# A change to a kernel

A Trainium2 kernel in raw Bass. Each change is traced through the code before it is run; then its result is given, and at the end why.

## The inputs

From the reference program:

~~~python
kernel_name = 'mk_decoder_preln_d1_seqx_r8_5eba38'
~~~

The reference program's inputs, by name, type and shape:

~~~text
x: float32 [2, 256, 512]
ctx_4096: float32 [2, 512, 512]
L0_attn_norm_w: float32 [512]
L0_attn_in_proj_w: float32 [18560, 512]
L0_attn_conv_w: float32 [10240, 4]
L0_attn_conv_b: float32 [10240]
L0_attn_dt_bias: float32 [128]
L0_attn_A_log: float32 [128]
L0_attn_Dp: float32 [128]
L0_attn_gnorm_w: float32 [8192]
L0_attn_out_proj_w: float32 [512, 8192]
L0_xattn_x1_scale: float32 [1]
L0_xattn_x1_zp: float32 [1]
L0_xattn_x2_scale: float32 [1]
L0_xattn_x2_zp: float32 [1]
L0_ffn_W: float32 [512, 512]
L0_ffn_b: float32 [512]
L0_ffn_A: float32 [512, 32]
L0_ffn_Bmat: float32 [32, 512]
L0_ffn_LiMEs: float32 [8, 32]
~~~

## The kernel

This version passes the check below. Parts that the changes do not touch are left out, as marked.

~~~python
import concourse.bass as bass
from concourse import mybir
from contextlib import ExitStack
D = 512
B, S = 2, 256
T = B * S
P = 128
TT = T // P
KT = D // P
HEADS, HD, GROUPS = 128, 64, 8
INNER = HEADS * HD
PAIRS = INNER // P
PPG = PAIRS // GROUPS
TAPS = 4
W_IN = 2 * KT * P
W_ALL = W_IN + D
N_PAR = 8
W_ROW = W_ALL + N_PAR
BC_W = 2 * KT * P
BC_ROW = BC_W + 2 * (TAPS + 1)
CTX = 512
EXPERTS, RANK = 8, 32
GATE = RANK + EXPERTS
MJ = S + P
EPS, EPS_RMS, EPS_G = 1e-5, 1e-5, 1e-5
CENTRE = 128.0
ROUND = 1.5 * 2.0 ** 23
OUT_SCALE = 16.0 / RANK
WARM_UP = 40
NEVER = -3.0e38
def late(count):
    return not isinstance(count, int) or count > 0
def build(nc, x_d, ctx_d, wdt_d, dtpar_d, normw_d, wmain_d, wbc_d, quant_d, wffn_d, ffnb_d,
          gate_d, bmat_d, limes_d, limest_d, out_d):
    f32, f32r, bf16 = mybir.dt.float32, mybir.dt.float32r, mybir.dt.bfloat16
    ALU, ACT, AX = mybir.AluOpType, mybir.ActivationFunctionType, mybir.AxisListType
    ds = bass.ds
    with ExitStack() as ctx:
        def sb(name, shape, dt=f32):
            return ctx.enter_context(nc.sbuf_tensor(name, shape, dt))
        def sem(name):
            return ctx.enter_context(nc.semaphore(name))
        cs_dram = nc.dram_tensor("cs_rows", [HEADS, T], f32).ap()
# ... lines 44 to 122 left out
        def ctxq(n):
            return ctx_raw[:, n - 1, :].bitcast(bf16)[:, 0:D] if n else ctx_first[:]
        def wffn(k, lower):
            if k < 2:
                return (wbc_lo if lower else wbc_hi)[:, k * D:(k + 1) * D]
            return (wffn_lo if lower else wffn_hi)[:, (k - 2) * D:(k - 1) * D]
        ps_out = ctx.enter_context(nc.psum_tensor("ps_out", [P, TT, D], f32))
        ps_h = ctx.enter_context(nc.psum_tensor("ps_h", [P, T], f32))
        ps_z = ctx.enter_context(nc.psum_tensor("ps_z", [P, T], f32))
        ps_y = ctx.enter_context(nc.psum_tensor("ps_y", [P, T], f32))
        ps_t = ctx.enter_context(nc.psum_tensor("ps_t", [P, T], f32))
# ... lines 134 to 146 left out
        dve_conv, dve_convbc, dve_hiddt = sem("dve_conv"), sem("dve_convbc"), sem("dve_hiddt")
# ... lines 148 to 152 left out
        pool_sq, pool_rstd = sem("pool_sq"), sem("pool_rstd")
# ... lines 154 to 163 left out
        def slots(eng, slot):
            for k in range(PPG):
                slot(eng, k, 0, k, True, False)
            with eng.Fori(1, GROUPS - 1) as g:
                for k in range(PPG):
                    slot(eng, PPG * g + k, g, k, False, False)
            for k in range(PPG):
                slot(eng, PPG * (GROUPS - 1) + k, GROUPS - 1, k, False, True)
        block = ctx.enter_context(nc.Block())
        @block.sync
        def _(eng):
# ... lines 175 to 191 left out
            def slot(eng, s, g, k, first, last):
                r = k % 4
                if not (first and k < 2):
                    if late(s - 3):
                        eng.wait_ge(dve_ylo, s - 3)
# ... lines 197 to 222 left out
        def _(eng):
# ... lines 224 to 240 left out
            def split_in(r4, r2):
                eng.tensor_scalar(win_hi[:, r2, :], w_raw[:, r4, 0:W_IN], 1.0, 0.0, ALU.mult,
                                  ALU.add).then_inc(pool_win, 1)
            def split_out(r4):
                eng.tensor_scalar(wout_hi[:, r4, :], w_raw[:, r4, W_IN:W_ALL], 1.0, 0.0,
                                  ALU.mult, ALU.add).then_inc(pool_wout, 1)
            def lower_in(r4, r2, n):
                eng.wait_ge(pool_win, n)
                eng.tensor_tensor(win_lo[:, r2, :], w_raw[:, r4, 0:W_IN], win_hi[:, r2, :].bitcast(f32),
                                  ALU.subtract).then_inc(low_win, 1)
            def lower_out(r4, n):
                eng.wait_ge(pool_wout, n)
                eng.tensor_tensor(wout_lo[:, r4, :], w_raw[:, r4, W_IN:W_ALL], wout_hi[:, r4, :].bitcast(f32),
                                  ALU.subtract).then_inc(low_wout, 1)
            def lower_bc(n):
                eng.wait_ge(pool_wbc, n)
                eng.tensor_tensor(wbc_lo[:], bc_raw[:, 0:BC_W], wbc_hi[:].bitcast(f32),
                                  ALU.subtract).then_inc(low_wbc, 1)
# ... lines 259 to 270 left out
            def own_sums(s, r2):
                eng.tensor_copy(cs_own[:, r2], cs_tok[:, :, ds(2 * s, 2)]).then_inc(pool_own, 1)
            never = eng.to_reg(NEVER)
            def select(r2):
                blocks = csx[:, r2].rearrange("p b h m -> p (b h) m")
                for to, at in ((0, 0), (S, P)):
                    eng.affine_select(out=blocks[:, :, to:to + P], in_=blocks[:, :, at:at + P],
                                      compare_op=ALU.is_ge, fill=never, base=0, pattern=[[0, 2 * B], [1, P]],
                                      channel_multiplier=-1).then_inc(pool_sel, 1)
# ... lines 280 to 283 left out
            def slot(eng, s, g, k, first, last):
                r2, r4 = k % 2, k % 4
                n4 = (k + 1) % 4
                if not (last and k == PPG - 1):
                    eng.wait_ge(w_in[n4], 16 * (2 * g + (k + 1) // 4 + 1))
                    if first and 0 < k < 3:
# ... lines 290 to 292 left out
                if k == 4:
                    eng.wait_ge(bc_in, 16 * (g + 2))
                    eng.wait_ge(pe_bc, 2 * g + 2)
                if not (last and k == PPG - 1):
                    if late(s):
                        eng.wait_ge(act_exp, s)
                    own_sums(s + 1, 1 - r2)
                if not (last and k == PPG - 1):
                    split_in(n4, (k + 1) % 2)
                    split_out(n4)
# ... lines 303 to 309 left out
                sum_squares(s, g, k, first)
                if k == 1 and not first:
                    eng.wait_ge(dve_ms, g)
                    eng.tensor_tensor(rstd[:], ms[:], half_neg[:], ALU.pow).then_inc(pool_rstd, 1)
            def sum_squares(s, g, k, first):
                if k == 1 or (first and k == 0):
                    return
                eng.wait_ge(act_sq, s)
                if k == 2:
                    if late(g):
                        eng.wait_ge(pe_ss, g)
                    eng.tensor_tensor(sqacc[:], sq[:, 0, :], sq[:, 1, :], ALU.add).then_inc(pool_sq, 1)
                else:
                    eng.wait_ge(pool_sq, (PPG - 1) * g + k - 2 if k else (PPG - 1) * (g - 1) + PPG - 2)
                    eng.tensor_tensor(sqacc[:], sqacc[:], sq[:, (k - 1) % 2, :], ALU.add).then_inc(pool_sq, 1)
# ... lines 325 to 329 left out
            def root(r, t):
                eng.wait_ge(ln_var, TT * r + t + 1)
                eng.tensor_tensor(lnr[:, r, t:t + 1], lnv[:, r, t:t + 1], half_neg[:, 0:1],
                                  ALU.pow).then_inc(ln_root, 1)
            def shift(t):
                eng.wait_ge(c_sum, 2)
                eng.wait_ge(r_add, t + 1)
                eng.tensor_tensor(qscaled[:, t, :], qscaled[:, t, :], ctxsum[:, t // 2, :], ALU.add).then_inc(x_shift, 1)
            def add_bias(t):
                eng.wait_ge(ffn_in, 64)
                eng.wait_ge(ln_out, TT + t + 1)
                eng.tensor_tensor(acc[:, t, :], acc[:, t, :], biasb[:], ALU.add).then_inc(bias_add, 1)
# ... lines 342 to 361 left out
        def _(eng):
# ... lines 363 to 371 left out
            def tap_bc(which, g, bank, out):
                base = BC_W + which * (TAPS + 1)
                eng.wait_ge(pe_bc, 2 * g + which + 1)
                if late(2 * g):
                    eng.wait_ge(act_bc, 2 * g + which)
                eng.activation(out, bank[:], ACT.Identity, bias=bc_raw[:, base + TAPS:base + TAPS + 1],
                               scale=bc_raw[:, base + TAPS - 1:base + TAPS]).then_inc(act_tapbc, 1)
            def silu_bc(which, g, src):
                eng.wait_ge(dve_convbc, 6 * g + 3 * which + 3)
                if late(2 * g):
                    eng.wait_ge(pe_cb, 2 * g)
                eng.activation(bcT[:, which, :], src, ACT.Silu).then_inc(act_bc, 1)
            def tap(s, g, k):
                r4 = k % 4
                eng.wait_ge(pe_hid, s + 1)
                eng.wait_ge(w_in[r4], 16 * (2 * g + k // 4 + 1))
                if late(s):
                    eng.wait_ge(act_hid, s)
                eng.activation(conv[:], ps_h[:], ACT.Identity, bias=w_raw[:, r4, W_ALL + 4:W_ALL + 5],
                               scale=w_raw[:, r4, W_ALL + 3:W_ALL + 4]).then_inc(act_tap, 1)
# ... lines 392 to 397 left out
            def slot(eng, s, g, k, first, last):
# ... lines 399 to 410 left out
                if k == 0:
                    tap_bc(1, g, ps_z, conv_bc[:])
                    silu_bc(1, g, conv_bc[:])
                if k == PPG - 1 and not last:
                    tap_bc(0, g + 1, ps_z, conv_bc[:])
                    silu_bc(0, g + 1, conv_bc[:])
# ... lines 417 to 419 left out
                finish_y(s, g, k, first)
                if not (last and k == PPG - 1):
                    decays(s + 1, k + 1)
                if first:
# ... lines 424 to 426 left out
            def decays(s, k):
                r2 = k % 2
                eng.wait_ge(pool_own, s + 1)
                eng.wait_ge(pool_sel, 2 * s + 2)
                if late(s - 1):
                    eng.wait_ge(pe_y, s - 1)
                for b in range(B):
                    for h in range(2):
                        for t, lo, n in ((2 * b, 0, S), (2 * b + 1, S, P)):
                            done = eng.activation(decay[:, r2, b, h, lo:lo + n], csx[:, r2, b, h, lo:lo + n],
                                                  ACT.Exp, bias=cs_own[:, r2, t, h:h + 1])
                done.then_inc(act_exp, 1)
            def hidden(s, k):
                eng.wait_ge(dve_conv, 3 * s + 3)
                if late(s - 1):
                    eng.wait_ge(dve_v, s - 1)
                eng.activation(hidT[:, k % 2, :], conv[:], ACT.Silu).then_inc(act_hid, 1)
            def gates(s, k):
                eng.wait_ge(pe_gate, s + 1)
                if late(s - 1):
                    eng.wait_ge(dve_yg, s - 1)
                eng.activation(gate[:, k % 2, :], ps_z[:], ACT.Silu).then_inc(act_gate, 1)
            def scale_context(k):
                if k == 0:
                    eng.wait_ge(ctx_in, 16)
                    eng.wait_ge(dve_half, 6)
                eng.activation(ctx_raw[:, k, :], ctx_raw[:, k, :], ACT.Identity, bias=qpar[:, 3:4],
                               scale=qinv[:, 1:2]).then_inc(act_ctx, 1)
            def finish_y(s, g, k, first):
                q2, q4 = (k - 1) % 2, (k - 1) % 4
                eng.wait_ge(dve_yg, s)
                if late(s - 2):
                    eng.wait_ge(pe_out, s - 2)
                eng.activation(y_hi[:, q2, :], yg[:, q2, :], ACT.Copy,
                               scale=w_raw[:, q4, W_ALL + 6:W_ALL + 7]).then_inc(act_yhi, 1)
                if not (first and k < 3):
                    gs, ks = (g, k - 3) if k >= 3 else (g - 1, k - 3 + PPG)
                    eng.wait_ge(pool_sq, (PPG - 1) * gs + max(ks, 1))
                eng.activation(sq[:, q2, :], yg[:, q2, :], ACT.Square).then_inc(act_sq, 1)
# ... lines 466 to 469 left out
            def column_sums(b):
                eng.wait_ge(c_mm, b + 1)
                eng.wait_ge(act_exp, PAIRS)
                eng.activation(ctxsum[:, b, :], work[2 + b][:], ACT.Identity, bias=qcon[:, 3:4],
                               scale=qcon[:, 0:1]).then_inc(c_sum, 1)
            def shifted(t):
                eng.wait_ge(x_mm, t + 1)
                eng.activation(rowsum[:, t:t + 1], ps_out[:, t, D // 2:D // 2 + 1], ACT.Copy,
                               scale=qcon[:, 1:2]).then_inc(r_sum, 1)
                eng.wait_ge(r_sum, t + 1)
                eng.wait_ge(q_round, t + 1)
                eng.activation(qscaled[:, t, :], work[t][:], ACT.Identity, bias=rowsum[:, t:t + 1]).then_inc(r_add, 1)
            def scaled(t):
                eng.wait_ge(ln_out, t + 1)
                eng.wait_ge(act_exp, PAIRS)
                eng.activation(qscaled[:, t, :], normed[:, t, :], ACT.Identity, bias=qpar[:, 1:2],
                               scale=qinv[:, 0:1]).then_inc(q_scaled, 1)
            def q_turned(t):
                eng.wait_ge(q_tr, t + 1)
                eng.wait_ge(dve_v, PAIRS)
                eng.activation(qT[:, t, :], ps_out[:, t, :].bitcast(bf16)[:, 0:D], ACT.Copy).then_inc(q_copy, 1)
            def n_upper(t):
                eng.wait_ge(n_tr, t + 1)
                eng.activation(xT_hi[:, t, :], ps_out[:, t, :], ACT.Copy).then_inc(n_hi, 1)
# ... lines 494 to 514 left out
            def gate_copy(t):
                eng.wait_ge(g_mm, t + 1)
                eng.activation(zh[:, t * P:(t + 1) * P], ps_out[0:GATE, t, 0:P], ACT.Copy).then_inc(g_copy, 1)
# ... lines 518 to 533 left out
        def _(eng):
            n_pre = [0]
            def pre(ins):
                n_pre[0] += 1
                ins.then_inc(pre_dve, 1)
# ... lines 539 to 577 left out
            def convolve(out, src, w, done, count):
                src_b = src.rearrange("p (b t) -> p b t", b=B)
                out_b = out.rearrange("p (b t) -> p b t", b=B)
                for n, back in enumerate((1, 2, 3)):
                    if n:
                        eng.wait_ge(done, count + n)
                    eng.scalar_tensor_tensor(out=out_b[:, :, back:], in0=src_b[:, :, 0:S - back],
                                             scalar=w[:, TAPS - 1 - back:TAPS - back], in1=out_b[:, :, back:],
                                             op0=ALU.mult, op1=ALU.add).then_inc(done, 1)
            def conv_group(which, g, bank, out):
                base = BC_W + which * (TAPS + 1)
                eng.wait_ge(act_tapbc, 2 * g + which + 1)
                convolve(out, bank[:], bc_raw[:, base:base + TAPS], dve_convbc, 6 * g + 3 * which)
# ... lines 591 to 604 left out
            def slot(eng, s, g, k, first, last):
                r2 = k % 2
                if not (first and k == 0):
                    scale_hidden(s, k)
                if k == 2 and not first:
                    add_group(g - 1)
                if k == PPG - 1 and not last:
                    conv_group(0, g + 1, ps_z, conv_bc[:])
                if k == 0:
# ... lines 614 to 616 left out
                if k == 0:
# ... lines 618 to 622 left out
                    eng.tensor_tensor(cbm[:, 0, :], ps_t[:, 0:MJ], causal[:], ALU.mult).then_inc(dve_cb, 1)
                if not (first and k == 0):
                    conv_hidden(s, k)
                if k == 1 and not first:
                    mean_squares(g - 1)
                if first and k == 1:
                    eng.wait_ge(pre_pool, 11 + TT)
                if not (first and k == 0):
                    combine(s, k)
                eng.wait_ge(act_exp, s + 1)
                if k == 0:
                    eng.wait_ge(dve_cb, 2 * g + 2)
                eng.tensor_tensor(decay[:, r2], decay[:, r2], cbm[:].unsqueeze(2).broadcast_to([P, B, 2, MJ]),
                                  ALU.mult).then_inc(dve_m, 1)
                if not (first and k == 0):
                    lower_y(s, k)
                if first and k == 0:
# ... lines 640 to 644 left out
            def conv_hidden(s, k):
                eng.wait_ge(act_tap, s + 1)
                convolve(conv[:], ps_h[:], w_raw[:, k % 4, W_ALL:W_ALL + TAPS], dve_conv, 3 * s)
            def constants():
                eng.wait_ge(qpar_in, 16)
                for n in range(2):
                    eng.reciprocal(qinv[:, n:n + 1], qpar[:, 2 * n:2 * n + 1]).then_inc(dve_half, 1)
                    eng.tensor_scalar(qcon[:, n:n + 1], qpar[:, 2 * n + 1:2 * n + 2], -1.0, CENTRE, ALU.mult,
                                      ALU.add).then_inc(dve_half, 1)
                eng.tensor_tensor(qcon[:, 2:3], qpar[:, 0:1], qpar[:, 2:3], ALU.mult).then_inc(dve_half, 1)
                eng.wait_ge(dve_half, 5)
                eng.tensor_scalar(qcon[:, 3:4], qcon[:, 0:1], qcon[:, 1:2], float(CTX), ALU.mult,
                                  ALU.mult).then_inc(dve_half, 1)
            def quantise_context(k):
                x = ctx_raw[:, k, :]
                eng.wait_ge(act_ctx, k + 1)
                eng.tensor_scalar(x, x, 0.0, 255.0, ALU.max, ALU.min).then_inc(dve_ctx, 1)
                eng.wait_ge(dve_ctx, 2 * k + 1)
                eng.tensor_scalar(ctxq(k), x, ROUND, -(ROUND + CENTRE), ALU.add, ALU.add).then_inc(dve_ctx, 1)
            def scale_hidden(s, k):
                q2 = (k - 1) % 2
                eng.wait_ge(pe_tr, s)
                if late(s - 2):
                    eng.wait_ge(pe_y, s - 2)
                own = dt_tok[:, :, ds(2 * (s - 1), 2)].unsqueeze(3).broadcast_to([P, TT, 2, HD])
                eng.tensor_tensor(hid_dt[:, q2].rearrange("p t (h c) -> p t h c", h=2),
                                  ps_t[:].rearrange("p (t h c) -> p t h c", t=TT, h=2), own,
                                  ALU.mult).then_inc(dve_hiddt, 1)
# ... lines 673 to 685 left out
            def lower_y(s, k):
                q2, q4 = (k - 1) % 2, (k - 1) % 4
                eng.wait_ge(act_yhi, s)
                eng.scalar_tensor_tensor(out=y_lo[:, q2, :], in0=yg[:, q2, :],
                                         scalar=w_raw[:, q4, W_ALL + 6:W_ALL + 7],
                                         in1=y_hi[:, q2, :].bitcast(f32), op0=ALU.mult,
                                         op1=ALU.subtract).then_inc(dve_ylo, 1)
            def mean_squares(g):
                eng.wait_ge(pe_ss, g + 1)
                eng.tensor_scalar(ms[:], ps_t[:, 0:TT], 1.0 / (INNER // GROUPS), EPS_G, ALU.mult,
                                  ALU.add).then_inc(dve_ms, 1)
            def add_group(g):
                eng.wait_ge(pool_rstd, g + 1)
                eng.wait_ge(pe_out, PPG * (g + 1))
                for t in range(TT):
                    add_tile(t)
            def add_tile(t):
                eng.scalar_tensor_tensor(out=acc[:, t, :], in0=ps_out[:, t, :], scalar=rstd[:, t:t + 1],
                                         in1=acc[:, t, :], op0=ALU.mult, op1=ALU.add).then_inc(dve_acc, 1)
            slots(eng, slot)
            scale_hidden(PAIRS, 0)
            combine(PAIRS, 0)
            lower_y(PAIRS, 0)
            eng.wait_ge(pe_ss, GROUPS)
            eng.tensor_reduce(ms[:], ps_t[:, 0:2 * TT].rearrange("p (n t) -> p t n", t=TT), AX.X, ALU.add).then_inc(dve_half, 1)
            eng.wait_ge(dve_half, 7)
            eng.tensor_scalar(ms[:], ms[:], 1.0 / (INNER // GROUPS), EPS_G, ALU.mult, ALU.add).then_inc(dve_ms, 1)
            eng.tensor_reduce(odd[:], ident[:].rearrange("p (n two) -> p n two", two=2)[:, :, 1], AX.X,
                              ALU.add).then_inc(dve_half, 1)
            eng.wait_ge(pool_rstd, GROUPS)
            eng.wait_ge(pe_out, PAIRS)
            def variance(r, t):
                eng.bn_stats(stats[:, t, :], acc[:, t, :]).then_inc(ln_step, 1)
                eng.wait_ge(ln_step, 2 * (TT * r + t) + 1)
                eng.bn_aggr(mv[:, t, :], stats[:, t, :]).then_inc(ln_step, 1)
                eng.wait_ge(ln_step, 2 * (TT * r + t) + 2)
                eng.tensor_scalar(lnv[:, r, t:t + 1], mv[:, t, 1:2], EPS, None, ALU.add).then_inc(ln_var, 1)
            def norm(r, t):
                eng.wait_ge(ln_root, TT * r + t + 1)
                if r:
                    eng.wait_ge(q_scaled, t + 1)
                eng.tensor_scalar(normed[:, t, :], acc[:, t, :], mv[:, t, 0:1], lnr[:, r, t:t + 1],
                                  ALU.subtract, ALU.mult).then_inc(ln_out, 1)
            def last_group(t):
                add_tile(t)
                eng.wait_ge(dve_acc, TT * (GROUPS - 1) + t + 1)
                variance(0, t)
            def quantise(t):
                eng.wait_ge(q_scaled, t + 1)
                eng.tensor_scalar(qscaled[:, t, :], qscaled[:, t, :], 0.0, 255.0, ALU.max, ALU.min).then_inc(q_step, 1)
                eng.wait_ge(q_step, t + 1)
                eng.tensor_scalar(qround[:, t, :], qscaled[:, t, :], ROUND, -(ROUND + CENTRE), ALU.add,
                                  ALU.add).then_inc(q_round, 1)
            def cross(t):
                eng.wait_ge(x_shift, t + 1)
                eng.scalar_tensor_tensor(out=acc[:, t, :], in0=qscaled[:, t, :], scalar=qcon[:, 2:3],
                                         in1=acc[:, t, :], op0=ALU.mult, op1=ALU.add).then_inc(x_add, 1)
                eng.wait_ge(x_add, t + 1)
                variance(1, t)
            def n_lower(t):
                eng.wait_ge(n_hi, t + 1)
                eng.tensor_tensor(xT_lo[:, t, :], ps_out[:, t, :], xT_hi[:, t, :].bitcast(f32),
                                  ALU.subtract).then_inc(n_lo, 1)
            last_group(0)
            last_group(1)
            norm(0, 0)
            last_group(2)
            norm(0, 1)
            quantise(0)
            last_group(3)
            norm(0, 2)
            quantise(1)
            norm(0, 3)
            quantise(2)
            quantise(3)
            cross(0)
            cross(1)
            norm(1, 0)
            cross(2)
            norm(1, 1)
            n_lower(0)
            cross(3)
            norm(1, 2)
            n_lower(1)
            norm(1, 3)
            n_lower(2)
            eng.wait_ge(bst_done, 1)
            eng.tensor_tensor(bst[RANK:2 * RANK, :], bmat, bst[0:RANK, :].bitcast(f32), ALU.subtract).then_inc(bstlo_done, 1)
            n_lower(3)
            n_mix = [0]
            def mix(ins):
                n_mix[0] += 1
                ins.then_inc(mix_dve, 1)
            def settle():
                eng.wait_ge(mix_dve, n_mix[0])
            hs, dl, lg, ex, pr, df, sg, wt, ab = (ffn_small[:, i] for i in range(9))
            wide = [P, TT, EXPERTS]
            eng.wait_ge(mix_pe, 1)
            eng.wait_ge(h_turned, 1)
            mix(eng.tensor_tensor(hs, ps_out[:, 2, 0:TT * EXPERTS].rearrange("p (t e) -> p t e", t=TT),
                                  biasb[:, 0:EXPERTS].unsqueeze(1).broadcast_to(wide), ALU.add))
            mix(eng.tensor_copy(dl, ps_out[:, 3, 0:TT * EXPERTS].rearrange("p (t e) -> p t e", t=TT)))
            settle()
            for n, src in enumerate((hs, dl)):
                mix(eng.scalar_tensor_tensor(out=(ab, wt)[n], in0=src, scalar=-1.0, in1=src, op0=ALU.mult, op1=ALU.max))
            settle()
            for n in range(2):
                mix(eng.tensor_reduce(ffn_one[:, 2, n:n + 1], (ab, wt)[n], AX.XY, ALU.max))
            settle()
            eng.wait_ge(dve_half, 8)
            mix(eng.tensor_scalar(ffn_one[:, 0, 0:2], ffn_one[:, 2, 0:2], odd[:], None, ALU.mult))
            assert n_mix[0] == MIX_ABS
            eng.wait_ge(mix_pool, 1)
            mix(eng.tensor_scalar(ffn_one[:, 3, 0:2], ffn_one[:, 1, 0:2], 1e-6, None, ALU.max))
            settle()
            mix(eng.reciprocal(ffn_one[:, 4, 0:2], ffn_one[:, 3, 0:2]))
            settle()
            mix(eng.tensor_scalar(hs, hs, ffn_one[:, 4, 0:1], 0.5, ALU.mult, ALU.mult))
            mix(eng.tensor_scalar(dl, dl, ffn_one[:, 4, 1:2], 0.5, ALU.mult, ALU.mult))
            settle()
            mix(eng.tensor_tensor(hs, hs, dl, ALU.add))
            settle()
            mix(eng.tensor_reduce(ffn_one[:, 5, :], hs, AX.X, ALU.max))
            settle()
            mix(eng.tensor_tensor(lg, hs, ffn_one[:, 5, :].unsqueeze(2).broadcast_to(wide), ALU.subtract))
            assert n_mix[0] == MIX_LOGITS
            eng.wait_ge(mix_act, 1)
            mix(eng.tensor_reduce(ffn_one[:, 6, :], ex, AX.X, ALU.add))
            settle()
            mix(eng.reciprocal(ffn_one[:, 7, :], ffn_one[:, 6, :]))
            settle()
            mix(eng.tensor_tensor(pr, ex, ffn_one[:, 7, :].unsqueeze(2).broadcast_to(wide), ALU.mult))
            settle()
            for t in range(TT):
                mix(eng.max(ab[:, t, :], pr[:, t, :]))
            settle()
            mix(eng.tensor_tensor(df, pr, ab[:, :, 1:2].broadcast_to(wide), ALU.subtract))
            assert n_mix[0] == MIX_THRESH
            eng.wait_ge(mix_act, 2)
            mix(eng.tensor_scalar(sg, sg, 1.0, None, ALU.add))
            settle()
            mix(eng.reciprocal(sg, sg))
            settle()
            mix(eng.tensor_tensor(wt, pr, sg, ALU.mult))
            settle()
            mix(eng.tensor_reduce(ffn_one[:, 5, :], wt, AX.X, ALU.add))
            settle()
            mix(eng.tensor_scalar(ffn_one[:, 5, :], ffn_one[:, 5, :], 1e-9, None, ALU.add))
            settle()
            mix(eng.reciprocal(ffn_one[:, 6, :], ffn_one[:, 5, :]))
            settle()
            mix(eng.tensor_tensor(wt, wt, ffn_one[:, 6, :].unsqueeze(2).broadcast_to(wide), ALU.mult))
            assert n_mix[0] == MIX_WT
            eng.wait_ge(mix_pe, 3)
            mix(eng.scalar_tensor_tensor(out=zp, in0=zh[0:RANK, :], scalar=OUT_SCALE, in1=ps_out[0:RANK, 0, :],
                                         op0=ALU.mult, op1=ALU.mult))
            assert n_mix[0] == MIX_ZP
            eng.wait_ge(mix_act, 4)
            mix(eng.tensor_tensor(zst[2 * RANK:3 * RANK, :], zp, zst[0:RANK, :].bitcast(f32), ALU.subtract))
            for t in range(TT):
                eng.wait_ge(d_mm, t + 1)
                eng.wait_ge(bias_add, t + 1)
                eng.tensor_tensor(acc[:, t, :], acc[:, t, :], work[t][:], ALU.add).then_inc(y_done, 1)
        @block.tensor
        def _(eng):
            mm = nc.tensor.matmul
            def tr(out, src, n=P):
                return nc.tensor.transpose(out, src, ident[:n, :n])
            def keep_up(bank, n):
                for _ in range(n):
                    mm(bank[:, 0:P], identb[:], identb[:], start=True, stop=True)
            eng.wait_ge(pre_pool, 9)
            keep_up(ps_t, WARM_UP)
            for t in range(TT):
                eng.wait_ge(pre_dve, DVE_H - TT + t + 1)
                for k in range(KT):
                    last = tr(ps_out[:, k, t * P:(t + 1) * P], hnorm[:, t, k * P:(k + 1) * P])
                    if t == TT - 1:
                        last.then_inc(pre_pe, 1)
            def project(out, w_hi, w_lo, done):
                n = 0
                for w, h in ((w_hi, hT_hi), (w_hi, hT_lo), (w_lo, hT_hi)):
                    for k in range(KT):
                        last = mm(out, w[:, k * P:(k + 1) * P], h[:, k, :], start=n == 0, stop=n == 3 * KT - 1)
                        n += 1
                last.then_inc(done, 1)
            for k in range(KT):
                eng.wait_ge(pre_act, 2 + k)
                mm(ps_h[:], wdt_hi[:, k * P:(k + 1) * P], hT_hi[:, k, :], start=k == 0, stop=False)
            eng.wait_ge(pre_dve, DVE_H)
            for k in range(KT):
                mm(ps_h[:], wdt_lo[:, k * P:(k + 1) * P], hT_hi[:, k, :], start=False, stop=False)
            for k in range(KT):
                eng.wait_ge(pre_dve, DVE_H + k + 1)
                last = mm(ps_h[:], wdt_hi[:, k * P:(k + 1) * P], hT_lo[:, k, :], start=False, stop=k == KT - 1)
            last.then_inc(pre_pe, 1)
            eng.wait_ge(low_wbc, 1)
            project(ps_z[:], wbc_hi[:, 0:KT * P], wbc_lo[:, 0:KT * P], pe_bc)
            def start_up():
                project(ps_y[:], wbc_hi[:, KT * P:], wbc_lo[:, KT * P:], pe_bc)
                eng.wait_ge(pre_dve, DVE_CS)
                for n, src in enumerate((dtT, csT)):
                    for t in range(TT):
                        last = tr(ps_out[:, n, t * P:(t + 1) * P], src[:, t * P:(t + 1) * P])
                    last.then_inc(pre_pe, 1)
                eng.wait_ge(dve_convbc, 3)
                project(ps_z[:], win_hi[:, 0, KT * P:], win_lo[:, 0, KT * P:], pe_gate)
            def slot(eng, s, g, k, first, last):
                r2 = k % 2
                eng.wait_ge(low_win, s + 1)
                if late(3 * s):
                    eng.wait_ge(dve_conv, 3 * s)
                if first and k == 0:
                    eng.wait_ge(pre_dve, DVE_V)
                project(ps_h[:], win_hi[:, r2, 0:KT * P], win_lo[:, r2, 0:KT * P], pe_hid)
                if first and k == 0:
                    start_up()
                if not (first and k == 0):
                    scan_heads(s, k)
                if k == 0:
                    eng.wait_ge(act_bc, 2 * g + 2)
                    if late(s):
                        eng.wait_ge(act_gate, s)
                    for b, bank in ((1, ps_y if first else ps_z), (0, ps_t)):
                        q = b * S
                        mm(bank[:, 0:S], bcT[:, 0, q:q + P], bcT[:, 1, q:q + S], start=True, stop=True)
                        mm(bank[:, S:MJ], bcT[:, 0, q + P:q + S], bcT[:, 1, q + P:q + S], start=True,
                           stop=True).then_inc(pe_cb, 1)
                if k == 1 and not first:
                    sum_channels(g - 1)
                if not (first and k == 0):
                    eng.wait_ge(act_gate, s)
                    if k == 0:
                        eng.wait_ge(dve_cb, 2 * g + 1)
                    if k == PPG - 1 and not last:
                        eng.wait_ge(dve_convbc, 6 * (g + 1) + 3)
                    project(ps_z[:], win_hi[:, r2, KT * P:], win_lo[:, r2, KT * P:], pe_gate)
                if not (first and k < 2):
                    project_out(s, g, k)
                eng.wait_ge(act_hid, s + 1)
                if k == 0:
                    eng.wait_ge(dve_cb, 2 * g + 2)
                if k == 1 and not first:
                    eng.wait_ge(dve_ms, g)
                for t in range(TT):
                    done = tr(ps_t[:, t * P:(t + 1) * P], hidT[:, r2, t * P:(t + 1) * P])
                done.then_inc(pe_tr, 1)
                if k >= PPG - 2 and not last:
                    which = k - (PPG - 2)
                    eng.wait_ge(low_wbc, g + 2)
                    eng.wait_ge(act_gate, s + 1)
                    project(ps_z[:], wbc_hi[:, which * KT * P:(which + 1) * KT * P],
                            wbc_lo[:, which * KT * P:(which + 1) * KT * P], pe_bc)
            def scan_heads(s, k):
                q2 = (k - 1) % 2
                eng.wait_ge(dve_hiddt, s)
                eng.wait_ge(dve_m, s)
                if late(s - 1):
                    eng.wait_ge(dve_v, s - 1)
                for b in range(B):
                    for src, lo, n in ((2 * b, 0, S), (2 * b + 1, S, P)):
                        for h in range(2):
                            done = mm(ps_y[h * HD:(h + 1) * HD, (b + 1) * S - n:(b + 1) * S],
                                      hid_dt[:, q2, src, h * HD:(h + 1) * HD], decay[:, q2, b, h, lo:lo + n],
                                      start=lo == 0, stop=lo > 0)
                done.then_inc(pe_y, 1)
            def project_out(s, g, k):
                pair, q2, q4 = (k - 2) % PPG, (k - 2) % 2, (k - 2) % 4
                eng.wait_ge(dve_ylo, s - 1)
                for t in range(TT):
                    if k == 2 and late(TT * g):
                        eng.wait_ge(dve_acc, TT * (g - 1) + t + 1)
                    for n, (y, w) in enumerate(((y_hi, wout_hi), (y_hi, wout_lo), (y_lo, wout_hi))):
                        done = mm(ps_out[:, t, :], y[:, q2, t * P:(t + 1) * P], w[:, q4, :],
                                  start=pair == 0 and n == 0, stop=pair == PPG - 1 and n == 2)
                done.then_inc(pe_out, 1)
            def sum_channels(g):
                eng.wait_ge(pool_sq, (PPG - 1) * (g + 1))
                for t in range(TT):
                    done = mm(ps_t[:, t:t + 1], sqacc[:, t * P:(t + 1) * P], ones[:], start=True, stop=True)
                done.then_inc(pe_ss, 1)
            slots(eng, slot)
            scan_heads(PAIRS, 0)
            project_out(PAIRS, GROUPS, 0)
            eng.wait_ge(pool_sq, (PPG - 1) * GROUPS - 1)
            eng.wait_ge(dve_hiddt, PAIRS)
            for t in range(TT):
                mm(ps_t[:, t:t + 1], sqacc[:, t * P:(t + 1) * P], ones[:], start=True, stop=True)
            eng.wait_ge(low_wout, PAIRS)
            project_out(PAIRS + 1, GROUPS, 1)
            eng.wait_ge(act_sq, PAIRS)
            for t in range(TT):
                done = mm(ps_t[:, TT + t:TT + t + 1], sq[:, (PAIRS - 1) % 2, t * P:(t + 1) * P], ones[:],
                          start=True, stop=True)
            done.then_inc(pe_ss, 1)
            eng.wait_ge(dve_ctx, 2 * PPG)
            eng.wait_ge(dve_v, PAIRS)
            eng.wait_ge(dve_ms, GROUPS)
            for b in range(B):
                for k in range(KT):
                    done = mm(work[2 + b][:], onesb[:], ctxq(b * KT + k), start=k == 0, stop=k == KT - 1)
                done.then_inc(c_mm, 1)
            def products(out, lower, upper, t, passes=(0, 1, 2)):
                for n in passes:
                    x, part = ((xT_hi, upper), (xT_hi, lower), (xT_lo, upper))[n]
                    for k in range(KT):
                        mm(out, x[:, t, k * P:(k + 1) * P], part(k), start=n == 0 and k == 0,
                           stop=n == 2 and k == KT - 1)
            def turn_rounded(t):
                eng.wait_ge(q_round, t + 1)
                eng.wait_ge(dve_acc, TT * (GROUPS - 1) + t + 1)
                bank = ps_out[:, t, :].bitcast(bf16)
                for k in range(KT):
                    done = nc.tensor.transpose(bank[:, k * P:(k + 1) * P], qround[:, t, k * P:(k + 1) * P], identb[:])
                done.then_inc(q_tr, 1)
            def cross(t):
                eng.wait_ge(q_copy, t + 1)
                for k in range(KT):
                    turned = qT[:, t, k * P:(k + 1) * P]
                    mm(work[t][:], turned, ctxq(t // 2 * KT + k), start=k == 0, stop=k == KT - 1)
                    done = mm(ps_out[:, t, D // 2:D // 2 + 1], turned, onesb[:, 0:1], start=k == 0, stop=k == KT - 1)
                done.then_inc(x_mm, 1)
            def turn_normed(t):
                eng.wait_ge(ln_out, TT + t + 1)
                for k in range(KT):
                    done = tr(ps_out[:, t, k * P:(k + 1) * P], normed[:, t, k * P:(k + 1) * P])
                done.then_inc(n_tr, 1)
            def gate_columns(t):
                eng.wait_ge(n_lo, t + 1)
                eng.wait_ge(gate_low, 1)
                n = 0
                for w, x in ((gate_hi, xT_hi), (gate_hi, xT_lo), (gate_lo, xT_hi)):
                    for k in range(KT):
                        done = mm(ps_out[0:GATE, t, 0:P], w[:, k, :], x[:, t, k * P:(k + 1) * P], start=n == 0,
                                  stop=n == 3 * KT - 1)
                        n += 1
                done.then_inc(g_mm, 1)
            def ffn(t, passes=(0, 1, 2)):
                eng.wait_ge(x_add, t + 1)
                eng.wait_ge(low_wbc, GROUPS + 2)
                products(work[t][:], lambda k: wffn(k, True), lambda k: wffn(k, False), t, passes)
            keep_up(work[0], 2 * WARM_UP)
            for t in range(TT):
                turn_rounded(t)
                if t >= 2:
                    eng.wait_ge(c_sum, t - 1)
                keep_up(work[t], WARM_UP // 5)
                cross(t)
            eng.wait_ge(r_add, 1)
            keep_up(work[0], WARM_UP // 3)
            turn_normed(0)
            keep_up(work[0], WARM_UP // 3)
            turn_normed(1)
            gate_columns(0)
            ffn(0, (0,))
            turn_normed(2)
            gate_columns(1)
            turn_normed(3)
            gate_columns(2)
            ffn(0, (1,))
            gate_columns(3)
            eng.wait_ge(g_copy, TT)
            for t in range(TT):
                done = nc.tensor.transpose(ps_out[:, 2, t * EXPERTS:(t + 1) * EXPERTS], zh[RANK:GATE, t * P:(t + 1) * P],
                                           ident[RANK:GATE, RANK:GATE])
            done.then_inc(h_turned, 1)
            for t in range(TT):
                done = mm(ps_out[:, 3, t * EXPERTS:(t + 1) * EXPERTS], zh[0:RANK, t * P:(t + 1) * P], limesT[:],
                          start=True, stop=True)
            done.then_inc(mix_pe, 1)
            ffn(0, (2,))
            ffn(1)
            ffn(2)
            ffn(3, (0,))
            eng.wait_ge(mix_dve, MIX_WT)
            for t in range(TT):
                done = tr(ps_out[0:EXPERTS, 1, t * P:(t + 1) * P], ffn_small[:, 7, t, :])
            done.then_inc(mix_pe, 1)
            eng.wait_ge(mix_act, 3)
            anchors = wT.rearrange("e (a two) -> e a two", two=2)[:, :, 1:2].broadcast_to([EXPERTS, T // 2, 2])
            mm(ps_out[0:RANK, 0, :], limes[:], anchors, start=True, stop=True).then_inc(mix_pe, 1)
            ffn(3, (1, 2))
            eng.wait_ge(mix_dve, MIX_ZP + 1)
            eng.wait_ge(mix_act, 5)
            eng.wait_ge(bstlo_done, 1)
            eng.wait_ge(bst_done, 2)
            for t in range(TT):
                mm(work[t][:], zst[:, t * P:(t + 1) * P], bst, start=False, stop=True,
                   skip_group_check=True).then_inc(d_mm, 1)
DVE_VAR = 2 * TT + 2
DVE_H = DVE_VAR + 1 + TT
DVE_HT = DVE_H + KT
DVE_R = DVE_HT + TT + 1
DVE_V = DVE_R + 1
DVE_ABS = DVE_V + 1
DVE_ONEP = DVE_ABS + 1
DVE_CS = DVE_ONEP + 4 + B
PE_DT = KT + 1
PE_TOK = PE_DT + 2
ACT_TOK = KT + 6
MIX_ABS = 7
MIX_LOGITS = MIX_ABS + 7
MIX_THRESH = MIX_LOGITS + 3 + TT + 1
MIX_WT = MIX_THRESH + 7
MIX_ZP = MIX_WT + 1
def lay_out(i):
    import numpy as np
    a = {k: np.asarray(x) for k, x in i.items()}
    def by_width(w):
        return w.T.reshape(KT, P, -1).transpose(1, 0, 2)
    win, conv_w, conv_b = a["L0_attn_in_proj_w"], a["L0_attn_conv_w"], a["L0_attn_conv_b"]
    gates, hidden = win[:INNER], win[INNER:2 * INNER]
    gn = GROUPS * P
    rows_b, rows_c = win[2 * INNER:2 * INNER + gn], win[2 * INNER + gn:2 * INNER + 2 * gn]
    rows_dt = win[2 * INNER + 2 * gn:]
    wout = a["L0_attn_out_proj_w"].T
    d_ch = np.repeat(a["L0_attn_Dp"], HD)
    gnorm = a["L0_attn_gnorm_w"]
    wmain = np.zeros((PAIRS, P, W_ROW), np.float32)
    for s in range(PAIRS):
        c = slice(s * P, (s + 1) * P)
        wmain[s, :, 0:KT * P] = by_width(hidden[c]).reshape(P, -1)
        wmain[s, :, KT * P:W_IN] = by_width(gates[c]).reshape(P, -1)
        wmain[s, :, W_IN:W_ALL] = wout[c]
        wmain[s, :, W_ALL:W_ALL + TAPS] = conv_w[c]
        wmain[s, :, W_ALL + 4] = conv_b[c]
        wmain[s, :, W_ALL + 5] = d_ch[c]
        wmain[s, :, W_ALL + 6] = gnorm[c]
    wbc = np.zeros((GROUPS, P, BC_ROW), np.float32)
    for g in range(GROUPS):
        c = slice(g * P, (g + 1) * P)
        for n, rows in enumerate((rows_b, rows_c)):
            at = BC_W + n * (TAPS + 1)
            cc = slice(INNER + n * gn + g * P, INNER + n * gn + (g + 1) * P)
            wbc[g, :, n * KT * P:(n + 1) * KT * P] = by_width(rows[c]).reshape(P, -1)
            wbc[g, :, at:at + TAPS] = conv_w[cc]
            wbc[g, :, at + TAPS] = conv_b[cc]
    return {
# ... lines 1124 to 1134 left out
def kernel(**inputs):
# ... lines 1136 to 1141 left out
    for name, a in lay_out(inputs).items():
        a = np.ascontiguousarray(a)
        arrays[f"in_{name}"] = a
        args.append(nc.dram_tensor(f"in_{name}", a.shape, mb.dt.from_np(a.dtype), kind="ExternalInput").ap())
    args.append(nc.dram_tensor("out_x", (B, S, D), mb.dt.float32, kind="ExternalOutput").ap())
# ... lines 1147 to 1150 left out
~~~

## The check

Each version is built for the chip and then run in the instruction-level simulator with its race detector on. The run must end, and the outputs must be finite and agree with the reference within bounds. A version can fail by a data race, a semaphore race, a deadlock, NaN or inf, wrong values, a read of memory that it has not written, or a refusal by the build. The simulator fills memory that was never written with NaN and refuses most reads of bytes that still belong to an earlier tile. The race detector takes semaphore waits and drains, with what follows from them, as order. Queue order serves between TensorE's matmuls and transposes, except in the row-tile case below; on another engine it does not order a compute instruction's write after an earlier compute instruction's read, whatever the distance. It also counts as data races, when nothing orders them, two engines on one PSUM bank and 32-partition quadrant, reads included; two matmuls from different row tiles of one tiling mode into one bank and quadrant; and two Pool instructions in which different Q7 cores both read or both write the same 16 partitions, the cores being counted from each operand's start partition. A wait on an engine's compute instruction covers its earlier compute instructions. Most reads of SBUF or PSUM bytes last written under another tensor's name are refused, padding included.

## Change 1, to the kernel above

~~~diff
--- before.py
+++ after.py
@@ -900,7 +900,7 @@
                 project(ps_h[:], win_hi[:, r2, 0:KT * P], win_lo[:, r2, 0:KT * P], pe_hid)
                 if first and k == 0:
                     start_up()
-                if not (first and k == 0):
+                if k == 0 and not first:
                     scan_heads(s, k)
                 if k == 0:
                     eng.wait_ge(act_bc, 2 * g + 2)
@@ -911,8 +911,6 @@
                         mm(bank[:, 0:S], bcT[:, 0, q:q + P], bcT[:, 1, q:q + S], start=True, stop=True)
                         mm(bank[:, S:MJ], bcT[:, 0, q + P:q + S], bcT[:, 1, q + P:q + S], start=True,
                            stop=True).then_inc(pe_cb, 1)
-                if k == 1 and not first:
-                    sum_channels(g - 1)
                 if not (first and k == 0):
                     eng.wait_ge(act_gate, s)
                     if k == 0:
@@ -920,6 +918,10 @@
                     if k == PPG - 1 and not last:
                         eng.wait_ge(dve_convbc, 6 * (g + 1) + 3)
                     project(ps_z[:], win_hi[:, r2, KT * P:], win_lo[:, r2, KT * P:], pe_gate)
+                if k > 0:
+                    scan_heads(s, k)
+                if k == 1 and not first:
+                    sum_channels(g - 1)
                 if not (first and k < 2):
                     project_out(s, g, k)
                 eng.wait_ge(act_hid, s + 1)
~~~

### Trace

1. The diff, hunk by hunk.
- Hunk 1: the early `scan_heads(s, k)` on TensorE now runs only for `k == 0 and not first`. It touches ps_y, hid_dt, decay and pe_y.
- Hunk 2: `sum_channels(g - 1)` leaves its place before the gate projection. It touches ps_t[:, 0:4], sqacc and pe_ss.
- Hunk 3: after the gate projection (ps_z, pe_gate) come `scan_heads` for `k > 0`, then `sum_channels` for k == 1 and not first.

2. Call counts. PPG = 8. Slot 0 has no scan; slots 1 to 7 take the late one; slot 8 (k=0, first false) the early one; slots 9 to 15 the late one. In the last group, slot 56 is early and 57 to 63 late, and `scan_heads(PAIRS, 0)` follows. Each slot s≥1 scans once, so pe_y is still s after slot s. pe_ss still reaches g at slot 8g+1.

3. Can the gate projection now overwrite ps_z too early, lacking the scan's waits on dve_m and dve_hiddt? Slot 1 waits `act_gate >= 1`, and gates(0) was the last ps_z reader. For s=8, order is unchanged and `dve_cb >= 2*g + 1` covers the product held in ps_z. Slot 9 waits act_gate 9. Slot 15 waits act_gate 15 and `dve_convbc >= 15`. The third convolution step follows act_tapbc and the reads of ps_z, so both readers are finished. Closed by `eng.wait_ge(act_gate, s)` and that convbc wait.

4. Does the convbc wait, now ahead of the scan, make a cycle at k=7 (s=7, g=0)? PE needs dve_convbc 9. VectorE's slot 7 runs scale_hidden (pe_tr 7, from PE slot 6), then conv_group(0, 1), before `combine`. That needs act_tapbc 3, from tap_bc(0, 1), needing pe_bc 3, issued at the end of PE slot 6. In the printed ACT order tap_bc precedes `finish_y(s, ...)`, the step needing dve_yg 7. The scan result of slot 7 is therefore not required. ACT lines 399-410 are left out; hidden(7) cannot precede tap_bc there, since it needs conv_hidden, which VectorE runs after conv_group.

5. Cycle through act_gate? PE slot s needs gates(s-1), which needs pe_gate s and dve_yg s-2. That yg count comes from VectorE slot s-2 by its numbering, after an earlier scan. PE slot s-1 supplies pe_gate s before its own scan. For s=2: pe_gate 2 comes from slot 1, and dve_yg is not waited for at all. No wait returns to pe_y s.

6. Cycle at k=1, s=9, g=1? VectorE mean_squares(0) waits pe_ss 1. PE must first pass the gate (act_gate 9) and the scan: dve_hiddt 9, dve_m 9, dve_v 8. scale_hidden(9) stands before mean_squares on VectorE, and the other two come from slot 8. sum_channels needs pool_sq 7, made in Pool slot 8 from act_sq 8, hence pe_y 8, the early scan. The chain ends.

7. ps_t hazards. sum_channels(0) overwrites columns transposed in slot 8, which scale_hidden(9) reads. The scan just before still waits `dve_hiddt >= s`. The later transposes wait `dve_ms >= g`. Pool refills sqacc at k=2 after `pe_ss >= g`. All order survives.

8. ps_y and scan operands. In slot 1, ps_y may still hold the first group's B·C product; dve_m 1 follows dve_cb 2 on VectorE, so it is read. Later overwrites wait `dve_v >= s - 1`. decays(s+1) writes decay parity (s+1)%2, the parity slot s scans, and waits pe_y s. scale_hidden(s) waits pe_y s-2 for its parity. Both name pe_y directly rather than borrowing pe_gate. Accumulation order inside scan_heads is unchanged, with head halves in separate column quadrants.

9. Did any consumer use pe_gate s+1 as proof of the scan? gates(s) writes gate parity s and waits dve_yg s-1. hidden(s) has dve_v s-1. Conversely pe_y now proves more than before. Pool's win buffers are read by the gate projection, whose readiness comes from `low_win >= s + 1`; their reuse waits lie partly in left-out slot lines, but the gate projection moved earlier relative to pe_y, so a pe_y based chain gets stronger and a pe_gate chain is unaffected.

10. project_out: still after the scan; it waits dve_ylo s-1, from the previous VectorE slot. finish_y(s) wants pe_out s-2, from PE slot s-1. VectorE add_group at k=2 wants pe_out 8g, given by slot 8g+1. No cycle. The PSUM page of the Trainium skill warns of two engines in one bank and quadrant; ps_z, ps_y and ps_t are each one full bank, and the guards above separate their engines.

11. Forecast: no fault found. The riskiest new access is the gate projection into ps_z at k=7 ahead of the scan; it closes with `eng.wait_ge(dve_convbc, 6 * (g + 1) + 3)`, whose producer needs nothing from the delayed scan. Residual doubt is the left-out waits in slot and combine. A pass is expected.

Verdict before the run: it passes the check (chance of passing: 89 in 100).

### Result

The version passed the check. It also gave the right result on a Trainium2 chip.

## Why change 1 passed

A near version failed with a data race:

~~~text
PsumBankConflict: PSUM bank conflict (core 0): PE WRITE(ps_t) and the earlier DVE READ(ps_t) both use PSUM bank 7, partitions 0-31, and nothing orders them: the earlier instruction is DVE instruction #136 and engine PE is only synchronized with DVE instructions through #133.
Prior Instruction I-2198 : DVE TensorTensor out=[dt.float32@hid_dt_set:[[1024, 128], [1, 512]]] in=[dt.float32@ps_t_set:[[512, 128], [1, 512]], dt.float32@dt_tok_set:R[DVE_tmp_2203][[512, 128], [128, 4], [1, 2], [0, 64]]] op=AluOpType.mult  update:S[dve_hiddt]++1
[cut]
~~~

From that version to this one:

~~~diff
--- before.py
+++ after.py
@@ -912,6 +912,4 @@
                         mm(bank[:, S:MJ], bcT[:, 0, q + P:q + S], bcT[:, 1, q + P:q + S], start=True,
                            stop=True).then_inc(pe_cb, 1)
-                if k == 1 and not first:
-                    sum_channels(g - 1)
                 if not (first and k == 0):
                     eng.wait_ge(act_gate, s)
@@ -923,4 +921,6 @@
                 if k > 0:
                     scan_heads(s, k)
+                if k == 1 and not first:
+                    sum_channels(g - 1)
                 if not (first and k < 2):
                     project_out(s, g, k)
~~~

The weakest place is bank ps_t in a slot with k == 1 and g > 0. Slot 8 leaves transposes in ps_t, and VectorE's `scale_hidden(9, 1)` reads them. `sum_channels(0)` then writes ps_t[:, 0:4], but its only wait is on `pool_sq`, which does not cover that read. The protection is borrowed: `scan_heads` begins with `eng.wait_ge(dve_hiddt, s)`, and the increment of `dve_hiddt` is on that very read. In the passing version `sum_channels` comes after `scan_heads`, so TensorE has already waited for dve_hiddt 9.

The near version delayed the scan behind the gate projection but left `sum_channels(g - 1)` before it. The message names PE WRITE(ps_t) against a DVE TensorTensor that reads ps_t and increments `dve_hiddt`, with PE synchronized only through DVE #133 while the read is #136. The write is likely `sum_channels(0)` in slot 9, since the message gives no id for it. The two hunks move just that call below the scan.

The rule that two engines on one bank and quadrant need an order comes from the check and the PSUM page; the message applies it. The kernel before the change had the same protection: in every slot after slot 0 its scan came right after the hidden projection, ahead of `sum_channels`.

The delayed scan adds no deadlock: gates(s - 1) and VectorE's k == 7 convolution need no result of scan s.

The trace in hindsight. The forecast was right. Step 7 decided it: "The scan just before still waits `dve_hiddt >= s`" is the exact order whose loss the near run reports. Step 11 ranked the ps_z projection as riskiest, while the near failure lies in ps_t. Step 5 is false in one phrase: "PE slot s-1 supplies pe_gate s before its own scan". When slot s-1 has k == 0 and is not first, as slot 8 does, the scan precedes the projection, and slot 0 has no scan; the chain ends all the same. Steps 4, 5 and 9 rest partly on left-out lines of slot and combine, and step 3 on the left-out lines for the ps_z product. The simulator pass settles those doubts for the check, and the chip run gave right values.

To carry over. When a block that starts with semaphore waits is moved later on a TensorE queue, list the following blocks that relied on those waits without stating them, and check each one's PSUM write against the last reader on another engine. Here `sum_channels`, with no `dve_hiddt` wait of its own, had to stay behind the one in `scan_heads`.
